# A change to a kernel

A Trainium2 kernel in raw Bass. Each change is traced through the code before it is run; then its result is given, and at the end why.

## The inputs

From the reference program:

~~~python
kernel_name = 'mk_adaln_d2_jaxref_r8_0104d7'
~~~

The reference program's inputs, by name, type and shape:

~~~text
L0_attn_x: float32 [8, 512, 128]
L0_attn_Wqkv: float32 [128, 384]
L0_attn_Wproj: float32 [128, 128]
L0_attn_bproj: float32 [128]
L0_attn_alpha: float32 [16]
L0_attn_beta: float32 [16]
L0_attn_gamma: float32 [16]
L0_attn_A: float32 [4, 16, 16]
L0_attn_Wphi1: float32 [4, 16, 8]
L0_attn_bphi1: float32 [4, 8]
L0_attn_Wphi2: float32 [4, 8, 2]
L0_attn_bphi2: float32 [4, 2]
L0_attn_Wpsi1: float32 [4, 16, 16]
L0_attn_bpsi1: float32 [4, 16]
L0_attn_ln_g: float32 [4, 16]
L0_attn_ln_b: float32 [4, 16]
L0_attn_Wpsi2: float32 [4, 16, 2]
L0_attn_bpsi2: float32 [4, 2]
L0_attn_mixing: float32 [4]
L0_attn_temp_scale: float32 []
L0_ffn_router_kernel_DE: float32 [128, 8]
L0_ffn_kernel_gating_EDF: float32 [8, 128, 256]
L0_ffn_kernel_up_EDF: float32 [8, 128, 256]
L0_ffn_kernel_down_EFD: float32 [8, 256, 128]
L0_c: float32 [8, 128]
L0_wmod: float32 [128, 768]
L1_attn_w_qkv: float32 [384, 128]
L1_attn_w_out: float32 [128, 128]
L1_attn_b_out: float32 [128]
L1_ffn_router_w: float32 [32, 128]
L1_ffn_router_bias: float32 [32]
L1_ffn_gate_w: float32 [32, 128, 128]
L1_ffn_up_w: float32 [32, 128, 128]
L1_ffn_down_w: float32 [32, 128, 128]
L1_ffn_sgate_w: float32 [512, 128]
L1_ffn_sup_w: float32 [512, 128]
L1_ffn_sdown_w: float32 [128, 512]
L1_c: float32 [8, 128]
L1_wmod: float32 [128, 768]
~~~

## The kernel

This version passes the check below. Parts that the changes do not touch are left out, as marked.

~~~python
from contextlib import ExitStack
import concourse.bass as bass
from concourse import mybir
F32 = mybir.dt.float32
F32R = mybir.dt.float32r
U32 = mybir.dt.uint32
ALU = mybir.AluOpType
ACT = mybir.ActivationFunctionType
AX = mybir.AxisListType
P = 128
NH = 16
HD = P // NH
HG = 4
NG = NH // HG
TOK = 512
NT = TOK // P
TEMPERATURE = 0.72
EPS = 1e-5
EXPERTS = [8, 32]
PER_EXPERT = [2, 1]
SHARED = [0, 4]
TOPK = [2, 4]
CHUNKS = [EXPERTS[l] * PER_EXPERT[l] + SHARED[l] for l in range(2)]
SHIFT_ROWS = 2
COPY0 = 8
M_SA, M_CA, M_GA, M_GAB, M_SB, M_CB, M_GB, M_PER = 0, 1, 2, 3, 4, 5, 6, 7
M_VAL = 14
# ... lines 28 to 43 stand in the diff
C_HEAD = 264
C_RQ, C_RK = 280, 296
C_RT = 312
C_BM = 440
C_IOTA = 504
C_SEL = 536
C_COLS = 568
# ... lines 51 to 55 left out
A_Q, A_K, A_V, A_O, A_COLS = 0, 512, 1024, 1152, 1280
def kernel_body(nc, xT, attw, alpha, beta, modw, consts, kaw, ffg, ffu, ffd0, ffg1, ffu1, ffd1,
                                 router0, router1, rbias, outT):
    NB = xT.shape[0]
    ctx = ExitStack()
    with ctx:
        def sb(name, shape, dt=F32):
# ... lines 63 to 75 stand in the diff
        rb = sb("rb", [P, EXPERTS[1]])
        MC = max(CHUNKS)
        whi = sb("whi", [P, 2, MC, P], F32R)
        wlo = sb("wlo", [P, 2, MC, P], F32R)
        wdn = sb("wdn", [P, MC, P])
        modb = sb("modb", [P, NB, M_COLS])
        mbn = sb("mbn", [P, 2])
# ... lines 83 to 86 left out
        msgn = sb("msgn", [P, 2, 2, NB])
        hsum = sb("hsum", [P, NB])
        kd = sb("kd", [P, 2, NB, NH])
        xn = sb("xn", [P, TOK])
        xa = sb("xa", [P, TOK])
        xe = sb("xe", [P, TOK])
        xc = sb("xc", [P, TOK])
        sq = sb("sq", [P, TOK])
# ... lines 95 to 101 stand in the diff
        pr = sb("pr", [P, P_TILES, TOK])
        stage = pr[:, :, :].rearrange("p a c -> p (a c)")
        alph = stage[:, 3 * TOK:4 * TOK]
        kw = xa[:, 0:K_COLS]
        kt = stage[:, 4 * TOK:4 * TOK + 14 * P].rearrange("p (a b) -> p a b", b=P)
        qst = sb("qst", [P, 3, TOK], F32R)
        kst = sb("kst", [P, 2, TOK])
        hit = sb("hit", [P, 2, TOK], F32R)
        kz = sb("kz", [P, KZ_SLOTS, HG, TOK], F32R)
        vx = sb("vx", [P, NT, NH, 32])
        mx = sb("mx", [P, NG, NT, HG])
# ... lines 113 to 122 left out
        r2 = sb("r2", [P, NT])
# ... lines 124 to 128 left out
        wd = sb("wd", [P, NT, P])
        c_in = sem("c_in")
        w_in = sem("w_in")
        g_in = sem("g_in")
# ... lines 133 to 135 left out
        pdve = sem("pdve")
        pact = sem("pact")
        ppe = sem("ppe")
        lmean = sem("lmean")
        lcent = sem("lcent")
        lsq = sem("lsq")
        lvar = sem("lvar")
        llog = sem("llog")
        lrs = sem("lrs")
        lnorm = sem("lnorm")
        lh = sem("lh")
        lsum = sem("lsum")
        scaled = sem("scaled")
        N_CONST = 9
        block = ctx.enter_context(nc.Block())
        PE_MOD, PE_QM, PE_QK, PE_P1, PE_AX, PE_PS, PE_MU, PE_VAR, PE_PH, PE_PSI, PE_KA = range(1, 12)
        ACT_SILU, ACT_ABS, ACT_PH1, ACT_VAR, ACT_RS, ACT_GELU = range(1, 7)
        D_HM, D_KD, D_QK, D_AX, D_PS, D_SQ, D_LNG, D_TERM, D_ALL = (
            PRE["hm"], PRE["kd"], PRE["qk"], PRE["ax"], PRE["psi"], PRE["sq"], PRE["lng"], PRE["term"], PRE["all"])
        def sems(l):
# ... lines 156 to 168 stand in the diff
        def pieces(l):
            return [(m, c0, min(PIECE, CHUNKS[l] - c0)) for m in range(2) for c0 in range(0, CHUNKS[l], PIECE)]
        def split_count(l, n):
            return l * len(pieces(0)) + n
        def staged(n):
            return ebuf[:, n % 4, :]
        srcx = [xT, x1T]
        dstx = [x1T, outT]
        STK = [("k", 0), ("q", 0), ("v", 0)] + [(w, t) for t in range(1, NG) for w in "kq"]
# ... lines 178 to 180 left out
        def at(b, per, k):
            reg, off = b
            return off * per + k if reg is None else reg * per + (off * per + k)
        def index(b):
            reg, off = b
            return off if reg is None else reg + off
        def is_batch(b, k):
            return b[0] is None and b[1] == k
# ... lines 189 to 294 stand in the diff
                    first = n == 0 and kind in ("k_mm", "k_hi", "k_lo", "q_mm", "q_hi", "q_lo", "v_mm", "v_copy")
                    if first or kind in N_KINDS:
                        ln, b = following
                    elif kind in X_KINDS:
                        ln, b = l, experts
                    else:
                        ln, b = l, attention
                    emit(ln, kind, n, b)
            phase(0, None, None, (0, (None, 0)))
            for l in range(2):
                phase(l, (None, 0), None, (l, (None, 1)), True)
                before(l, (None, 1))
                with eng.Fori(1, NB - 1) as i:
                    before(l, (i, 0))
                    phase(l, (i, 0), (i, -1), (l, (i, 1)))
                before(l, (None, NB - 1))
                phase(l, (None, NB - 1), (None, NB - 2), None)
                phase(l, None, (None, NB - 1), (1, (None, 0)) if l == 0 else None)
        @block.sync
        def _(sp):
            sp.dma_start(cst[:, :], consts).then_inc(c_in, 16)
            sp.dma_start(kw, kaw).then_inc(c_in, 16)
            for l in range(2):
                sp.dma_start(stage[:, l * 768:(l + 1) * 768], modw[l]).then_inc(c_in, 16)
            sp.dma_start(aw[:, :], attw[0]).then_inc(c_in, 16)
            sp.dma_start(alph, alpha.partition_broadcast(P)).then_inc(c_in, 16)
            sp.dma_start(bet[:, :], beta.partition_broadcast(P)).then_inc(c_in, 16)
            sp.dma_start(rw[0][:, :], router0).then_inc(c_in, 16)
            sp.dma_start(rw[1][:, :], router1).then_inc(c_in, 16)
            sp.dma_start(rb[:, :], rbias.partition_broadcast(P)).then_inc(w_in, 16)
            sp.dma_start(xn[:, :], xT[0, :, :]).then_inc(px_in, 16)
            with sp.Fori(1, NB) as i:
# ... lines 327 to 332 stand in the diff
                    sp.wait_ge(S[0]["x_out"], at(b, 16, 16))
                    sp.wait_ge(S[0]["cent0"], NB)
                sp.dma_start(xn[:, :], srcx[l][index(b), :, :]).then_inc(S[l]["xn_in"], 16)
            def load_attention(l, b):
                wait(sp, S[l]["xa1"], at(b, 1, 0))
                if l == 1:
                    sp.wait_ge(S[0]["x_out"], at(b, 16, 16))
                    sp.wait_ge(S[0]["xa1"], NB)
                sp.dma_start(xa[:, :], srcx[l][index(b), :, :]).then_inc(S[l]["xa_in"], 16)
# ... lines 342 to 376 stand in the diff
            s0.then_inc(zero_p, 1)
            nc.gpsimd.memset(vx[:, :, :, :], 0.0).then_inc(zero_p, 1)
            pool.wait_ge(zero_p, 2)
# ... lines 380 to 402 stand in the diff
            pe.wait_ge(c_in, 16 * N_CONST)
            pe.wait_ge(pact, ACT_SILU)
            for l in range(2):
                for j in range(6):
                    last = mm(ps[:, 0, (l * 6 + j) * NB:(l * 6 + j + 1) * NB],
                              stage[:, l * 768 + j * P:l * 768 + (j + 1) * P], sc[:, l, :], start=True, stop=True)
            last.then_inc(ppe, 1)
            def moments(i):
                pe.wait_ge(px_in, i * 16 + 16)
                wait(pe, lcent, i)
                mm(ps[:, 6, :], ones, xn[:, :], start=True, stop=True).then_inc(lmean, 1)
                pe.wait_ge(lsq, i + 1)
                wait(pe, llog, i)
                mm(ps[:, 7, :], ones, sq[:, :], start=True, stop=True).then_inc(lvar, 1)
# ... lines 417 to 419 left out
            pe.wait_ge(pdve, D_HM)
# ... lines 421 to 423 left out
            for n, c in enumerate((C_RQ, C_RK)):
                last = mm(ps[0:16, 2, 0:P], cst[:, c:c + 16], kd[:, n, :, :].rearrange("p a b -> p (a b)"),
# ... lines 426 to 443 left out
            misc = [S[0]["cent0"], 0]
            def take(semaphore, value):
                wait(pe, *misc)
                misc[:] = [semaphore, value]
            def emit(l, kind, n, b):
                s = S[l]
                E, NCH = EXPERTS[l], CHUNKS[l]
                EC = E * PER_EXPERT[l]
# ... lines 452 to 460 left out
                elif kind in ("var0", "var1"):
# ... lines 462 to 464 left out
                    mm(m, ones, sq[:, :], start=True, stop=True).then_inc(s["mom" + k], 1)
                elif kind in ("k_mm", "q_mm"):
# ... lines 467 to 471 left out
                    mm(m, aw[:, c:c + P], h[:, :], start=True, stop=True).then_inc(s["stk_mm"], 1)
                elif kind == "v_mm":
                    take(s["stk_r"], at(b, 9, STK.index(("v", 0)) + 1))
                    for q in range(NT):
                        last = mm(m[:, q * P:(q + 1) * P], h[:, q * P:(q + 1) * P], aw[:, A_V:A_V + P],
                                  start=True, stop=True)
                    last.then_inc(s["stk_mm"], 1)
                elif kind == "score":
                    t, q, j = n // GT, n % GT // HG, n % HG
# ... lines 481 to 488 stand in the diff
                    take(s["sh_r"], at(b, 4, n + 1))
                    for q in range(NT):
                        last = nc.tensor.transpose(m[:, q * P:(q + 1) * P], shc[:, q, :], ident)
                    last.then_inc(s["sh_mm"], 1)
                elif kind == "turned":
                    t, k, j = n // GT, n % GT // HG, n % HG
                    if n % GT == 0:
                        pe.wait_ge(s["sh_q"], at(b, 4, t + 1))
                    wait(pe, s["p_r"] if l == 0 else s["y_p"], at(b, NS, n - 1))
                    mm(ps[:, B_ST + n % 2, :], kz[:, t % KZ_SLOTS, j, k * P:(k + 1) * P], qst[:, Q_SLOT[t], :],
                       start=True, stop=True).then_inc(s["st_mm"], 1)
                elif kind == "pv":
                    t, k = n // NT, n % NT
                    pe.wait_ge(s["p_r"], at(b, NS, 4 * n + 4) if l == 0 else at(b, NS // 2, 2 * n + 2))
                    if k == 0:
                        wait(pe, s["o_c"], at(b, 4, t))
                    if n == 0:
                        pe.wait_ge(s["stk_r"], at(b, 9, STK.index(("v", 0)) + 1))
                    for j in range(HG):
                        last = mm(ps[32 * j:32 * j + 32, B_PV, :], vx[:, k, HG * t + j, :],
                                  pr[:, (4 * n + j) % P_TILES, :], start=(k == 0), stop=(k == NT - 1))
                    last.then_inc(s["pv"], 1)
                elif kind == "sums_tr":
                    pe.wait_ge(s["o_c"], at(b, 4, n + 1))
                    take(s["o_n"], at(b, 4, n + 1))
                    for q in range(NT):
                        last = nc.tensor.transpose(m[:, q * P:(q + 1) * P], o[:, q * P:(q + 1) * P], ident)
                    last.then_inc(s["o_tr"], 1)
                elif kind == "a_tr":
                    pe.wait_ge(s["o_n"], at(b, 4, 4))
                    take(s["a_ev"], at(b, 1, 1))
                    for q in range(NT):
                        last = nc.tensor.transpose(m[:, q * P:(q + 1) * P], a[:, q, :], ident)
                    last.then_inc(s["a_tr"], 1)
                elif kind == "proj":
                    take(s["xa1"], at(b, 1, 1))
                    mm(m, aw[:, A_O:A_O + P], o[:, :], start=True, stop=True).then_inc(s["proj"], 1)
                elif kind == "route_mm":
                    pe.wait_ge(s["hr1"], at(b, 1, 1))
                    take(s["rt_d"], at(b, RT_N[l], 1))
                    for q in range(NT):
                        last = mm(m[:, q * E:(q + 1) * E], h1[:, q * P:(q + 1) * P], rw[l][:, :],
                                  start=True, stop=True)
                    last.then_inc(s["rt_mm"], 1)
                elif kind == "w_tr":
                    pe.wait_ge(s["w_c"], at(b, 1, 1))
                    take(s["w_r"], at(b, 1, 1))
                    for q in range(NT):
                        last = nc.tensor.transpose(m[:, q * P:(q + 1) * P], wd[:, q, :], ident)
                    last.then_inc(s["w_tr"], 1)
                elif kind in ("gate", "up"):
                    g = kind == "gate"
# ... lines 541 to 556 stand in the diff
                    mm(bank, whi[:, w, n, :], hhi[:, :], start=False, stop=True).then_inc(s["g_mm" if g else "u_mm"], 1)
                elif kind == "down":
                    pe.wait_ge(s["h_r"], at(b, NCH, n + 1))
                    mm(ps[:, B_ACC, :], wdn[:, n, :], hid[:, n % 2, :], start=(n == 0), stop=(n == NCH - 1))\
                        .then_inc(s["dn"], 1)
            def before(l, b):
                misc[:] = [S[l]["xa1"], at(b, 1, 0)]
                if is_batch(b, 1):
                    pe.wait_ge(wsp, split_count(l, len(pieces(l))))
                    pe.wait_ge(wspd, split_count(l, len(pieces(l))))
                    pe.wait_ge(g_in, 16 * (l + 1))
            pe.wait_ge(pdve, D_ALL)
            phases(pe, emit, before)
        @block.scalar
        def _(act):
            act.preload_act_table_set("silu_and_others")
# ... lines 573 to 576 left out
            for g in range(2):
                last = nc.scalar.activation(mabs[:, :, g, :],
                                            ps[:, 0, 0:12 * NB].rearrange("p (a b c) -> p a b c", a=2, b=6)[
                                                :, :, 2 + 3 * g, :], ACT.Abs)
            last.then_inc(pact, 1)
# ... lines 582 to 599 left out
            def emit(l, kind, n, b):
                s = S[l]
                E, NCH = EXPERTS[l], CHUNKS[l]
# ... lines 603 to 647 left out
                elif kind == "a_copy":
# ... lines 649 to 653 left out
                    else:
                        nc.scalar.activation(o[:, :], m, ACT.Copy).then_inc(s["a_ev"], 1)
                elif kind == "split":
                    w, c0, k = pieces(l)[n]
                    act.wait_ge(wstg[n % 4], 16 * (split_count(l, n) // 4) + 16)
                    nc.scalar.activation(whi[:, w, c0:c0 + k, :].rearrange("p a b -> p (a b)"), staged(n),
                                         ACT.Copy).then_inc(wsp, 1)
                elif kind == "h_hi":
                    act.wait_ge(s["norm1"], at(b, 1, 1))
                    act.wait_ge(s["mbxr"], at(b, 1, 1))
                    o0 = l * M_PER + M_SB
                    nc.scalar.activation(hhi[:, :], xc[:, :], ACT.Identity, scale=mbx[:, o0 + 1:o0 + 2],
                                         bias=mbx[:, o0:o0 + 1]).then_inc(s["hhir"], 1)
                elif kind == "route_exp" or (kind == "route_exp2" and l == 0):
                    act.wait_ge(s["rt_d"], at(b, RT_N[l], RT_EXP if kind == "route_exp" else RT_EXP2))
# ... lines 669 to 684 stand in the diff
                        nc.scalar.activation(v, v, ACT.Exp, scale=-1.0).then_inc(s["sil_r"], 1)
            act.wait_ge(pdve, D_ALL)
            phases(act, emit, lambda l, b: None)
        @block.vector
        def _(dve):
            ve = nc.vector
            count = [0]
            def link(ins, name=None):
                count[0] += 1
                ins.then_inc(pdve, 1)
                dve.wait_ge(pdve, count[0])
# ... lines 696 to 702 stand in the diff
            dve.wait_ge(pact, ACT_ABS)
            for l in range(2):
                mp = ps[:, 0, l * 6 * NB:(l + 1) * 6 * NB].rearrange("p (a b) -> p b a", a=6)
                for g in range(2):
                    o0 = l * M_PER + (M_SA if g == 0 else M_SB)
                    link(ve.tensor_copy(modb[:, :, o0], mp[:, :, 3 * g]))
                    link(ve.tensor_scalar(modb[:, :, o0 + 1], mp[:, :, 3 * g + 1], 1.0, None, ALU.add))
# ... lines 710 to 716 left out
            def normed(i):
                dve.wait_ge(lmean, i + 1)
                wait(dve, lh, 2 * i)
                ve.tensor_tensor(xc[:, :], xn[:, :], ps[:, 6, :], ALU.subtract).then_inc(lcent, 1)
# ... lines 721 to 734 left out
            link(ve.tensor_scalar(hsum[:, :], hsum[:, :], 1.0 / TOK, None, ALU.mult), "hm")
# ... lines 736 to 742 left out
            link(ve.tensor_copy(kt[0:16, 0, :], ps[0:16, 2, 0:P]), "qk")
            dve.wait_ge(ppe, PE_AX)
            link(ve.tensor_copy(kt[0:64, 1, :], ps[0:64, 4, 0:P]), "ax")
            dve.wait_ge(ppe, PE_PS)
            link(ve.tensor_scalar(kt[0:64, 2, :], ps[0:64, 5, 0:P], kw[0:64, K_BS1:K_BS1 + 1], None, ALU.add), "psi")
            dve.wait_ge(ppe, PE_MU)
            link(ve.tensor_tensor(kt[0:64, 3, :], kt[0:64, 2, :], ps[0:64, 4, 0:P], ALU.subtract))
            link(ve.tensor_tensor(kt[0:64, 4, :], kt[0:64, 3, :], kt[0:64, 3, :], ALU.mult), "sq")
# ... lines 751 to 771 left out
            def emit(l, kind, n, b):
                s = S[l]
                E, NCH = EXPERTS[l], CHUNKS[l]
                EC = E * PER_EXPERT[l]
                m = ps[:, B_MISC, :]
                def bc(t):
                    return t.unsqueeze(2).to_broadcast([P, NT, E])
                le, ee, re, me = lg[:, :, 0:E], ex[:, :, 0:E], rsc[:, :, 0:E], msk[:, :, 0:E]
                K = TOPK[l]
# ... lines 781 to 809 left out
                    ve.tensor_tensor(hlo[:, :], h1, hhi[:, :].bitcast(F32), ALU.subtract).then_inc(s["hlor"], 1)
                elif kind == "k_lo":
                    p = STK_K[n]
                    dve.wait_ge(s["stk_t"], at(b, 8, SPLITS.index(p) + 1))
                    wait(dve, s["kzr"], at(b, 16, 4 * n - 4))
                    ve.scalar_tensor_tensor(out=kst[:, n % 2, :], in0=m, scalar=cst[:, C_ONE2:C_ONE2 + 1],
                                            in1=hit[:, 0, :].bitcast(F32), op0=ALU.add, op1=ALU.subtract)\
                        .then_inc(s["stk_r"], 1)
                elif kind == "q_lo":
                    p = STK_Q[n]
                    dve.wait_ge(s["stk_t"], at(b, 8, SPLITS.index(p) + 1))
                    wait(dve, s["st_mm"], at(b, NS, GT if n == NG - 1 else 0))
                    ve.tensor_tensor(qst[:, Q_SLOT[n], :], m, hit[:, 1, :].bitcast(F32), ALU.subtract)\
                        .then_inc(s["stk_r"], 1)
                elif kind == "v_copy":
                    dve.wait_ge(s["stk_mm"], at(b, 9, STK.index(("v", 0)) + 1))
                    wait(dve, s["pv"], at(b, 16, 0))
                    ve.tensor_copy(vx[:, :, :, 0:HD], m.rearrange("p (a b c) -> p a b c", a=NT, b=NH))\
                        .then_inc(s["stk_r"], 1)
# ... lines 829 to 835 stand in the diff
                        bg = bet[:, HG * t:HG * t + HG].unsqueeze(1).to_broadcast([P, NT, HG])
                        if l == 0:
                            ve.tensor_tensor(mxb[:, :, :], mx[:, t, :, :], bg, ALU.add).then_inc(s["sh_b"], 1)
                        else:
                            ve.tensor_scalar(mxb[:, :, :], mx[:, t, :, :], 1.0, None, ALU.add).then_inc(s["sh_b"], 1)
                        dve.wait_ge(s["sh_b"], at(b, 4, t + 1))
                        wait(dve, s["sh_mm"], at(b, 4, t))
                        for r in range(SHIFT_ROWS):
                            if l == 0:
                                last = ve.tensor_tensor(cols[:, :, :, r], bg, mxb[:, :, :], ALU.subtract)
                            else:
                                last = ve.tensor_scalar(cols[:, :, :, r], mxb[:, :, :], -1.0, None, ALU.mult)
                        last.then_inc(s["sh_c"], 1)
                elif kind == "shift_lo":
                    dve.wait_ge(s["sh_t"], at(b, 4, n + 1))
                    ve.tensor_tensor(shr[:, :], m, shr[:, :].bitcast(F32), ALU.subtract).then_inc(s["sh_r"], 1)
                elif kind == "cubic":
                    dve.wait_ge(s["sq_p"], at(b, NS, n + 1))
# ... lines 854 to 879 left out
                elif kind == "split":
                    w, c0, k = pieces(l)[n]
# ... lines 882 to 900 left out
                elif kind == "route3":
                    dve.nop(nofuse=True)
                    for q in range(NT):
                        last = ve.max(top[:, q, :], rsc[:, q, 0:E])
                    rt(s, l, b, 7, last)
                    dve.nop(nofuse=True)
                    for q in range(NT):
                        last = ve.max_index(topi[:, q, :], top[:, q, :], rsc[:, q, 0:E])
                    rt(s, l, b, 8, last)
                    rt(s, l, b, 9, ve.tensor_copy(topf[:, :, :], topi[:, :, :]))
                elif kind == "route4":
                    iota = cst[:, C_IOTA:C_IOTA + E]
                    for q in range(NT):
                        last = ve.tensor_tensor(eq[:, q, 0:E, 0:K], iota.unsqueeze(2).to_broadcast([P, E, K]),
# ... lines 915 to 921 left out
                elif kind == "route5":
                    if l == 0:
                        dve.wait_ge(s["rt_e"], at(b, 2, 2))
                        rt(s, l, b, 13, ve.tensor_tensor(re, ee, me, ALU.mult))
                    rt(s, l, b, 14 - l, ve.tensor_reduce(r1[:, :], re, AX.X, ALU.add))
                    if l == 0:
                        rt(s, l, b, 15, ve.tensor_scalar(r1[:, :], r1[:, :], 2.0, None, ALU.mult))
# ... lines 929 to 959 stand in the diff
                    ve.scalar_tensor_tensor(out=xe[:, :], in0=ps[:, B_ACC, :], scalar=mbx[:, g0:g0 + 1],
                                            in1=xe[:, :], op0=ALU.mult, op1=ALU.add).then_inc(s["xf"], 1)
            phases(dve, emit, lambda l, b: None)
# ... lines 963 to 969 stand in the diff
    z["xT"] = x.transpose(0, 2, 1)
    def stack(w):
        s = np.zeros((P, NG, HG, 32), np.float32)
        v = w.reshape(P, NG, HG, HD)
        for r in range(3):
            s[:, :, :, COPY0 + HD * r:COPY0 + HD * (r + 1)] = v
# ... lines 976 to 1058 left out
~~~

## The check

Each version is built for the chip and then run in the instruction-level simulator with its race detector on. The run must end, and the outputs must be finite and agree with the reference within bounds. A version can fail by a data race, a semaphore race, a deadlock, NaN or inf, wrong values, a read of memory that it has not written, or a refusal by the build. The simulator fills memory that was never written with NaN and refuses most reads of bytes that still belong to an earlier tile.

## Change 1, to the kernel above

~~~diff
--- before.py
+++ after.py
@@ -28,16 +28,24 @@
 M_COLS = 16
 GT = NT * HG
 NS = NG * GT
-TLAG = GT + 6
-PV_LAG = [2, 3]
+TLAG = [GT + 6, GT + 6]
+PV_LAG = [2, 4]
+AFTER = [1, 1]
 P_TILES = 8
 KZ_SLOTS = 3
 Q_SLOT = [0, 1, 2, 0]
 CHUNK_STEP = [4, 2]
-CHUNK0 = 16
-LAST_SLOT = 97
+CHUNK0 = 18
+LAGS = [{"spread": 0, "gate": 0, "silu": 1, "weigh": 1, "up": 2, "hidden": 3, "down": 5},
+        {"spread": 0, "gate": 0, "silu": 1, "weigh": 1, "up": 2, "hidden": 3, "down": 4}]
+ORDER = [["load_attention", "load_next", "k_hi", "q_hi", "shift_hi", "sums", "a_copy", "w_hi", "cubic", "score",
+          "turned", "recip", "split", "hidden", "silu", "weigh", "gate", "up", "down", "pv", "k_lo", "q_lo",
+          "shift_lo", "heads", "v_copy", "centre0", "centre1", "rstd0", "norm0", "rstd1", "norm1", "h_hi", "h_lo",
+          "route1", "route_exp", "route2", "route3", "route4", "route_exp2", "route5", "result", "add", "spread",
+          "k_mm", "q_mm", "v_mm", "shift_tr", "sums_tr", "a_tr", "proj", "mean0", "var0", "mean1", "var1",
+          "route_mm", "w_tr"]] * 2
 X_KINDS = ("mean1", "centre1", "var1", "rstd1", "norm1", "h_hi", "h_lo", "route_mm", "route1", "route2", "route3",
-           "route4", "route5", "route_exp", "route_exp2", "w_tr", "w_hi", "w_lo", "gate", "silu", "up", "hidden",
+           "route4", "route5", "route_exp", "route_exp2", "w_tr", "w_hi", "spread", "gate", "silu", "weigh", "up", "hidden",
            "down", "result")
 C_ID, C_ONES = 0, 128
 C_LOQ, C_LOK, C_LOS, C_LOW, C_ONE2 = 256, 257, 258, 259, 260
@@ -63,13 +71,15 @@
             return ctx.enter_context(nc.sbuf_tensor(name, shape, dt))
         def sem(name):
             return ctx.enter_context(nc.semaphore(name))
+        w_rows = nc.dram_tensor("w_rows", [2, NB, max(EXPERTS), TOK], F32, kind="Internal").ap()
         x1T = nc.dram_tensor("x1T", [NB, P, TOK], F32, kind="Internal").ap()
         ps = ctx.enter_context(nc.psum_tensor("ps", [P, 8, TOK], F32))
-        B_S, B_ST, B_PV, B_MISC, B_G, B_U, B_ACC = 0, 1, 3, 4, 5, 6, 7
+        B_S = [[0, 1], [0]]
+        B_ST, B_PV, B_MISC, B_ACC = 2, 4, 5, 7
+        B_G, B_U = [6, 1], [6, 6]
         cst = sb("cst", [P, C_COLS])
         ident = cst[:, C_ID:C_ID + P]
         ones = cst[:, C_ONES:C_ONES + P]
-        selr = sb("selr", [P, 32], F32R)
         aw = sb("aw", [P, A_COLS])
         bet = sb("bet", [P, NH])
         rw = [sb(f"rw{l}", [P, EXPERTS[l]]) for l in range(2)]
@@ -95,7 +105,8 @@
         h = sb("h", [P, TOK])
         hhi = sb("hhi", [P, TOK], F32R)
         hlo = sb("hlo", [P, TOK], F32R)
-        wst = sb("wst", [P, TOK], F32R)
+        wt = sb("wt", [32, TOK])
+        wbr = sb("wbr", [P, 2, TOK])
         ebuf = sb("ebuf", [P, 4, TOK])
         sil, hid = ebuf[:, 0:2, :], ebuf[:, 2:4, :]
         h1 = ebuf[:, 3, :]
@@ -156,13 +167,14 @@
             names = ("xn_in xa_in x_out mbnr mbar mbxr mom0 cent0 sqd0 logv0 rstd0 norm0 hr0 "
                      "mom1 cent1 sqd1 logv1 rstd1 norm1 hr1 stk_mm stk_t stk_r kzr s_mm s_red "
                      "sh_b sh_c sh_mm sh_t sh_r sh_q st_mm p_r pv o_c o_tr o_rc o_n a_tr a_ev proj xa1 xa2 "
-                     "hhir hlor rt_mm rt_d rt_e w_c w_tr w_t w_r wb g_mm u_mm sil_r a_r t_r h_r dn xf").split()
+                     "hhir hlor rt_mm rt_d rt_e w_c w_tr w_r w_out g_mm u_mm sil_r a_r t_r h_r dn xf").split()
             if l == 1:
                 names += ["sq_p", "y_p", "ln_p", "e_r", "l_r"]
             return {n: sem(f"{n}{l}") for n in names}
         S = [sems(0), sems(1)]
         wsp = sem("wsp")
         wspd = sem("wspd")
+        wb_in = [sem(f"wb_in{n}") for n in range(2)]
         wstg = [sem(f"wstg{n}") for n in range(4)]
         ffw = [(ffg, ffu, ffd0), (ffg1, ffu1, ffd1)]
         PIECE = 4
@@ -189,106 +201,57 @@
         def wait(eng, semaphore, value):
             if not isinstance(value, int) or value > 0:
                 eng.wait_ge(semaphore, value)
+        def stacked(t, w, slot):
+            return [(slot, w + "_mm", t), (slot + 1, w + "_hi", t), (slot + 1, w + "_lo", t)]
         def slots(l, attention, experts, following, weights):
             EC, NCH, STEP = EXPERTS[l] * PER_EXPERT[l], CHUNKS[l], CHUNK_STEP[l]
-            for g in range(LAST_SLOT + 1):
-                chunk = {lag: (g - CHUNK0 - lag) // STEP for lag in range(4)
-                         if experts and g >= CHUNK0 + lag and (g - CHUNK0 - lag) % STEP == 0
-                         and (g - CHUNK0 - lag) // STEP < NCH}
-                u = g - TLAG
-                if attention:
-                    for t in range(NG):
-                        if t >= 1 and g == GT * t - 9:
-                            yield "k_hi", t
-                        if t >= 1 and g == GT * t - 7:
-                            yield "q_hi", t
-                        if g == GT * t + 19:
-                            yield "shift_hi", t
-                        if g == GT * t + 40 + l:
-                            yield "sums", t
-                    if g == 95:
-                        yield "a_copy", 0
-                if following and g in (87, 89):
-                    yield "k_hi" if g == 87 else "q_hi", 0
-                if experts and g == 17:
-                    yield "w_hi", 0
-                if attention:
-                    if l == 1 and 1 <= u <= NS:
-                        yield "cubic", u - 1
-                    if g < NS:
-                        yield "score", g
-                    if 0 <= u < NS:
-                        yield "turned", u
-                    if l == 1 and u >= 3 and u % 2 and (u - 3) // 2 < NS // 2:
-                        yield "recip", (u - 3) // 2
-                if weights and g >= 3 and (g - 3) % 4 == 0 and (g - 3) // 4 < len(pieces(l)):
-                    yield "split", (g - 3) // 4
-                if 2 in chunk:
-                    yield "hidden", chunk[2]
-                if 3 in chunk:
-                    yield "down", chunk[3]
-                if 1 in chunk:
-                    yield "silu", chunk[1]
-                if 0 in chunk:
-                    yield "gate", chunk[0]
-                v = u - 5 - l
-                if attention and v >= 0 and v % 4 == 0 and v // 4 < NG * NT:
-                    yield "pv", v // 4
-                if attention:
-                    for t in range(NG):
-                        if t >= 1 and g == GT * t - 9:
-                            yield "k_lo", t
-                        if t >= 1 and g == GT * t - 7:
-                            yield "q_lo", t
-                        if g == GT * t + 19:
-                            yield "shift_lo", t
-                        if g == GT * t + 43:
-                            yield "heads", t
-                if following:
-                    if g == 69:
-                        yield "centre0", 0
-                    if g == 73:
-                        yield "rstd0", 0
-                    if g == 75:
-                        yield "norm0", 0
-                    if g in (87, 89):
-                        yield "k_lo" if g == 87 else "q_lo", 0
-                    if g == 93:
-                        yield "v_copy", 0
-                if experts:
-                    for slot, kind in ((1, "centre1"), (5, "rstd1"), (6, "norm1"), (7, "h_hi"), (8, "h_lo"),
-                                       (11, "route1"), (12, "route_exp"), (12, "route2"), (13, "route3"),
-                                       (14, "route4"), (15, "route_exp2"), (15, "route5"), (17, "w_lo"),
-                                       (CHUNK0 + STEP * (NCH - 1) + 5, "result")):
-                        if g == slot:
-                            yield kind, 0
-                if attention and g == 97:
-                    yield "add", 0
-                if attention:
-                    for t in range(NG):
-                        if t >= 1 and g == GT * t - 10:
-                            yield "k_mm", t
-                        if t >= 1 and g == GT * t - 8:
-                            yield "q_mm", t
-                        if g == GT * t + 18:
-                            yield "shift_tr", t
-                        if g == GT * t + 42:
-                            yield "sums_tr", t
-                    if g == 94:
-                        yield "a_tr", 0
-                    if g == 96:
-                        yield "proj", 0
-                if following:
-                    for slot, kind in ((68, "mean0"), (72, "var0"), (86, "k_mm"), (88, "q_mm"), (92, "v_mm")):
-                        if g == slot:
-                            yield kind, 0
-                if experts:
-                    for slot, kind in ((0, "mean1"), (4, "var1"), (10, "route_mm"), (16, "w_tr")):
-                        if g == slot:
-                            yield kind, 0
-                if 1 in chunk:
-                    yield "up", chunk[1]
-        N_KINDS = ("mean0", "centre0", "var0", "rstd0", "norm0")
+            pv0 = TLAG[l] + PV_LAG[l] + HG - 1
+            end = AFTER[l] + pv0 + 4 * (NG * NT - 1)
+            once = []
+            if attention:
+                once += [(0, "load_attention", 0)]
+                for t in range(NG):
+                    if t >= 1:
+                        once += stacked(t, "k", GT * t - 10) + stacked(t, "q", GT * t - 8)
+                    once += [(GT * t + 18, "shift_tr", t), (GT * t + 19, "shift_hi", t), (GT * t + 19, "shift_lo", t)]
+                    s = pv0 + GT * t + 4 * (NT - 1) + AFTER[l]
+                    s2 = s + (s + 1) % 2 + 1
+                    once += [(s, "sums", t), (s2, "sums_tr", t), (s2 + 1, "heads", t)]
+                e = end + end % 2 + 4
+                once += [(e, "a_tr", 0), (e + 1, "a_copy", 0), (e + 2, "proj", 0), (e + 3, "add", 0)]
+            if following:
+                k0 = TLAG[l] + NS
+                once += [(40 if attention or experts else 0, "load_next", 0), (68, "mean0", 0), (69, "centre0", 0),
+                         (72, "var0", 0), (73, "rstd0", 0), (75, "norm0", 0)]
+                once += stacked(0, "k", k0) + stacked(0, "q", k0 + 2) + [(end + end % 2 + 8, "v_mm", 0), (end + end % 2 + 9, "v_copy", 0)]
+            if experts:
+                once += [(0, "mean1", 0), (1, "centre1", 0), (4, "var1", 0), (5, "rstd1", 0), (6, "norm1", 0),
+                         (7, "h_hi", 0), (8, "h_lo", 0), (10, "route_mm", 0), (11, "route1", 0), (12, "route_exp", 0),
+                         (12, "route2", 0), (13, "route3", 0), (14, "route4", 0), (15, "route_exp2", 0),
+                         (15, "route5", 0), (16, "w_tr", 0), (17, "w_hi", 0),
+                         (CHUNK0 + STEP * (NCH - 1) + LAGS[l]["down"] + 2, "result", 0)]
+                for c in range(NCH):
+                    for kind, lag in LAGS[l].items():
+                        if kind == "spread":
+                            if c < EC and c % PER_EXPERT[l] == 0:
+                                once += [(CHUNK0 + STEP * c + lag, kind, c // PER_EXPERT[l])]
+                        elif kind != "weigh" or c < EC:
+                            once += [(CHUNK0 + STEP * c + lag, kind, c)]
+            if attention:
+                for n in range(NS):
+                    once += [(n, "score", n), (TLAG[l] + n, "turned", n)]
+                    if l == 1:
+                        once += [(TLAG[l] + n + 1, "cubic", n)]
+                        if n % 2:
+                            once += [(TLAG[l] + n + 2, "recip", n // 2)]
+                for n in range(NG * NT):
+                    once += [(pv0 + 4 * n, "pv", n)]
+            if weights:
+                once += [(3 + 4 * n, "split", n) for n in range(len(pieces(l)))]
+            once.sort(key=lambda e: (e[0], ORDER[l].index(e[1]), e[2]))
+            for _, kind, n in once:
+                yield kind, n
+        N_KINDS = ("load_next", "mean0", "centre0", "var0", "rstd0", "norm0")
         def phases(eng, emit, before):
             def phase(l, attention, experts, following, weights=False):
                 for kind, n in slots(l, attention, experts, following, weights):
@@ -327,6 +290,14 @@
                 sp.wait_ge(lcent, i)
                 sp.dma_start(xn[:, :], xT[i, :, :]).then_inc(px_in, 16)
             sp.wait_ge(lcent, NB)
+            def route(l, b):
+                sp.wait_ge(S[l]["w_r"], at(b, 1, 1))
+                sp.dma_start(w_rows[l, index(b), 0:EXPERTS[l], :], wt[0:EXPERTS[l], :]).then_inc(S[l]["w_out"], 16)
+                sp.wait_ge(S[l]["w_out"], at(b, 16, 16))
+            def spread(l, b, e):
+                if e >= 2:
+                    sp.wait_ge(S[l]["t_r"], at(b, EXPERTS[l] * PER_EXPERT[l], (e - 1) * PER_EXPERT[l]))
+                sp.dma_start(wbr[:, e % 2, :], w_rows[l, index(b), e, :].partition_broadcast(P))                    .then_inc(wb_in[e % 2], 16)
             def load_next(l, b):
                 wait(sp, S[l]["cent0"], at(b, 1, 0))
                 if l == 1:
@@ -342,35 +313,36 @@
             def store(l, b):
                 sp.wait_ge(S[l]["xf"], at(b, 1, 1))
                 sp.dma_start(dstx[l][index(b), :, :], xe[:, :]).then_inc(S[l]["x_out"], 16)
-            load_next(0, (None, 0))
-            for l in range(2):
-                s = S[l]
-                if l == 0:
-                    sp.wait_ge(pdve, D_ALL)
-                load_attention(l, (None, 0))
-                load_next(l, (None, 1))
-                if l == 1:
-                    sp.wait_ge(S[0]["dn"], NB * CHUNKS[0])
-                    sp.wait_ge(S[0]["h_r"], NB * CHUNKS[0])
-                for n, (m, c0, k) in enumerate(pieces(l)):
+            def emit(l, kind, n, b):
+                if kind == "load_next":
+                    load_next(l, b)
+                elif kind == "load_attention":
+                    if l == 0 and is_batch(b, 0):
+                        sp.wait_ge(pdve, D_ALL)
+                    load_attention(l, b)
+                elif kind == "w_hi":
+                    route(l, b)
+                elif kind == "spread":
+                    spread(l, b, n)
+                elif kind == "result":
+                    store(l, b)
+                elif kind == "split":
+                    if n == 0:
+                        if l == 1:
+                            sp.wait_ge(S[0]["dn"], NB * CHUNKS[0])
+                            sp.wait_ge(S[0]["h_r"], NB * CHUNKS[0])
+                        sp.dma_start(wdn[:, 0:CHUNKS[l], :].rearrange("p a b -> p (a b)"), ffw[l][2])                            .then_inc(g_in, 16)
+                    w, c0, k = pieces(l)[n]
                     if n >= 4:
                         sp.wait_ge(wsp, split_count(l, n - 3))
                         sp.wait_ge(wspd, split_count(l, n - 3))
-                    sp.dma_start(staged(n), ffw[l][m][:, c0 * P:(c0 + k) * P]).then_inc(wstg[n % 4], 16)
-                    if n == 3:
-                        sp.dma_start(wdn[:, 0:CHUNKS[l], :].rearrange("p a b -> p (a b)"), ffw[l][2]).then_inc(g_in, 16)
-                with sp.Fori(1, NB - 1) as i:
-                    load_attention(l, (i, 0))
-                    load_next(l, (i, 1))
-                    store(l, (i, -1))
-                load_attention(l, (None, NB - 1))
-                store(l, (None, NB - 2))
-                if l == 0:
-                    sp.wait_ge(s["proj"], NB)
+                    sp.dma_start(staged(n), ffw[l][w][:, c0 * P:(c0 + k) * P]).then_inc(wstg[n % 4], 16)
+                elif kind == "add" and l == 0 and is_batch(b, NB - 1):
+                    sp.wait_ge(S[0]["proj"], NB)
                     sp.dma_start(aw[:, :], attw[1]).then_inc(w_in, 16)
-                    load_next(1, (None, 0))
-                store(l, (None, NB - 1))
-                sp.wait_ge(s["x_out"], NB * 16)
+            phases(sp, emit, lambda l, b: None)
+            for l in range(2):
+                sp.wait_ge(S[l]["x_out"], NB * 16)
         @block.gpsimd
         def _(pool):
             s0 = nc.gpsimd.memset(kz[:, :, :, :].bitcast(F32).rearrange("p a b c -> p (a b c)"), 0.0)
@@ -380,23 +352,43 @@
             nc.gpsimd.memset(vx[:, :, :, HD:HD + 1], 1.0).then_inc(ones_set, 1)
             nc.gpsimd.memset(shc[:, :, :], 0.0).then_inc(ones_set, 1)
             nc.gpsimd.memset(wd[:, :, :], 0.0).then_inc(ones_set, 1)
+            full = [None, 0]
+            quad = [None, 0]
+            def after(last):
+                if last[0] is not None:
+                    pool.wait_ge(*last)
+                    last[0] = None
             def emit(l, kind, n, b):
                 s = S[l]
                 if kind == "k_lo":
-                    wait(pool, s["sh_q"], at(b, 4, max(n - 1, 0)))
+                    after(full)
                     pool.wait_ge(s["stk_r"], at(b, 9, STK_K[n] + 1))
                     wait(pool, s["st_mm"], at(b, NS, GT if n == KZ_SLOTS else 0))
                     pool.nop(nofuse=True)
                     for j in range(HG):
                         q = slice(32 * j, 32 * j + 32)
                         nc.gpsimd.tensor_copy(kz[q, n % KZ_SLOTS, j, :], kst[q, n % 2, :]).then_inc(s["kzr"], 1)
+                    quad[:] = [s["kzr"], at(b, 16, 4 * n + 4)]
                 elif kind == "shift_lo":
-                    pool.wait_ge(s["kzr"], at(b, 16, 4 * min(n + 2, NG)))
+                    after(quad)
                     pool.wait_ge(s["sh_r"], at(b, 4, n + 1))
                     q = Q_SLOT[n]
                     nc.gpsimd.tensor_tensor(qst[:, q, :], qst[:, q, :].bitcast(F32), shr[:, :].bitcast(F32),
                                             ALU.add).then_inc(s["sh_q"], 1)
-            phases(pool, emit, lambda l, b: None)
+                    full[:] = [s["sh_q"], at(b, 4, n + 1)]
+                elif kind == "weigh":
+                    EC = EXPERTS[l] * PER_EXPERT[l]
+                    after(quad)
+                    pool.wait_ge(s["a_r"], at(b, CHUNKS[l], n + 1))
+                    e = n // PER_EXPERT[l]
+                    pool.wait_ge(wb_in[e % 2], at(b, 8 * EXPERTS[l], 8 * NB * EXPERTS[0] * l + 16 * (e // 2) + 16))
+                    v = sil[:, n % 2, :]
+                    nc.gpsimd.tensor_tensor(v, v, wbr[:, e % 2, :], ALU.mult).then_inc(s["t_r"], 1)
+                    full[:] = [s["t_r"], at(b, EC, n + 1)]
+            def before(l, b):
+                full[0] = None
+                quad[:] = [S[l]["kzr"], at(b, 16, 4)]
+            phases(pool, emit, before)
         @block.tensor
         def _(pe):
             mm = nc.tensor.matmul
@@ -481,8 +473,8 @@
                     if n % GT == 0:
                         pe.wait_ge(s["kzr"], at(b, 16, 4 * t + 4))
                         pe.wait_ge(s["stk_r"], at(b, 9, STK_Q[t] + 1))
-                    wait(pe, s["s_red"], at(b, NS, n))
-                    mm(ps[:, B_S, :], qst[:, Q_SLOT[t], q * P:(q + 1) * P], kz[:, t % KZ_SLOTS, j, :],
+                    wait(pe, s["s_red"], at(b, NS, n + 1 - len(B_S[l])))
+                    mm(ps[:, B_S[l][n % len(B_S[l])], :], qst[:, Q_SLOT[t], q * P:(q + 1) * P], kz[:, t % KZ_SLOTS, j, :],
                        start=True, stop=True).then_inc(s["s_mm"], 1)
                 elif kind == "shift_tr":
                     pe.wait_ge(s["sh_c"], at(b, 4, n + 1))
@@ -541,16 +533,11 @@
                     if g and n == 0:
                         pe.wait_ge(s["hhir"], at(b, 1, 1))
                         pe.wait_ge(s["hlor"], at(b, 1, 1))
-                    if not g and n < EC:
-                        if n == 0:
-                            pe.wait_ge(s["w_r"], at(b, 1, 1))
-                        take(s["t_r"], at(b, EC, n + 1))
-                        e = n // PER_EXPERT[l]
-                        mm(m, selr[:, e:e + 1].to_broadcast([P, P]), wst[:, :], start=True, stop=True)\
-                            .then_inc(s["wb"], 1)
-                    if n >= 1:
-                        pe.wait_ge(s["a_r" if g else "h_r"], at(b, NCH, n))
-                    bank = ps[:, B_G if g else B_U, :]
+                    if l == 0 and not g:
+                        pe.wait_ge(s["a_r"], at(b, NCH, n + 1))
+                    elif n >= 1:
+                        pe.wait_ge(s["a_r" if l == 1 and g else "h_r"], at(b, NCH, n))
+                    bank = ps[:, B_G[l] if g else B_U[l], :]
                     w = 0 if g else 1
                     mm(bank, wlo[:, w, n, :], hhi[:, :], start=True, stop=False)
                     mm(bank, whi[:, w, n, :], hlo[:, :], start=False, stop=False)
@@ -669,16 +656,16 @@
                     nc.scalar.activation(ex[:, :, 0:E], lg[:, :, 0:E], ACT.Exp).then_inc(s["rt_e"], 1)
                 elif kind == "w_hi":
                     act.wait_ge(s["w_tr"], at(b, 1, 1))
-                    nc.scalar.activation(wst[:, :], m, ACT.Copy, scale=cst[:, C_LOW:C_LOW + 1]).then_inc(s["w_t"], 1)
+                    nc.scalar.activation(wt[:, :], m[0:32, :], ACT.Copy).then_inc(s["w_r"], 1)
                 elif kind == "gate":
                     act.wait_ge(s["g_mm"], at(b, NCH, n + 1))
                     if n >= 2:
                         act.wait_ge(s["h_r"], at(b, NCH, n - 1))
                     v = sil[:, n % 2, :]
                     if l == 0:
-                        nc.scalar.activation(v, ps[:, B_G, :], ACT.Tanh, scale=0.5).then_inc(s["sil_r"], 1)
+                        nc.scalar.activation(v, ps[:, B_G[l], :], ACT.Tanh, scale=0.5).then_inc(s["sil_r"], 1)
                     else:
-                        nc.scalar.activation(v, ps[:, B_G, :], ACT.Exp, scale=-1.0).then_inc(s["e_r"], 1)
+                        nc.scalar.activation(v, ps[:, B_G[l], :], ACT.Exp, scale=-1.0).then_inc(s["e_r"], 1)
                         act.wait_ge(s["e_r"], at(b, NCH, n + 1))
                         nc.scalar.activation(v, v, ACT.Ln, bias=1.0).then_inc(s["l_r"], 1)
                         act.wait_ge(s["l_r"], at(b, NCH, n + 1))
@@ -696,7 +683,6 @@
                 if name:
                     assert PRE[name] == count[0], (name, count[0])
             dve.wait_ge(c_in, 16 * N_CONST)
-            link(ve.tensor_copy(selr[:, :], cst[:, C_SEL:C_SEL + 32]))
             link(ve.scalar_tensor_tensor(out=aw[:, A_Q:A_Q + 512], in0=aw[:, A_Q:A_Q + 512],
                                          scalar=float(HD) ** -0.5 / TEMPERATURE, in1=alph,
                                          op0=ALU.mult, op1=ALU.mult))
@@ -829,7 +815,7 @@
                 elif kind == "score":
                     t, q, j = n // GT, n % GT // HG, n % HG
                     dve.wait_ge(s["s_mm"], at(b, NS, n + 1))
-                    ve.tensor_reduce(mx[:, t, q, j:j + 1], ps[:, B_S, :], AX.X, ALU.max).then_inc(s["s_red"], 1)
+                    ve.tensor_reduce(mx[:, t, q, j:j + 1], ps[:, B_S[l][n % len(B_S[l])], :], AX.X, ALU.max).then_inc(s["s_red"], 1)
                     if n % GT == GT - 1:
                         dve.wait_ge(s["s_red"], at(b, NS, n + 1))
                         cols = shc[:, :, :].rearrange("p a (j r) -> p a j r", r=32)[:, :, :, 0:SHIFT_ROWS]
@@ -929,31 +915,25 @@
                     else:
                         rt(s, l, b, 14, ve.tensor_scalar(r1[:, :], r1[:, :], 1e-12, None, ALU.max))
                     rt(s, l, b, RT_N[l], ve.reciprocal(r2[:, :], r1[:, :]))
-                    for r in range(2):
-                        last = ve.tensor_tensor(wd[:, :, 32 * r:32 * r + E], re, bc(r2[:, :]), ALU.mult)
-                    last.then_inc(s["w_c"], 1)
-                elif kind == "w_lo":
-                    dve.wait_ge(s["w_t"], at(b, 1, 1))
-                    ve.tensor_tensor(wst[:, :], m, wst[:, :].bitcast(F32), ALU.subtract).then_inc(s["w_r"], 1)
+                    ve.tensor_tensor(wd[:, :, 0:E], re, bc(r2[:, :]), ALU.mult).then_inc(s["w_c"], 1)
                 elif kind == "silu":
                     dve.wait_ge(s["sil_r"], at(b, NCH, n + 1))
                     v = sil[:, n % 2, :]
                     if l == 0:
-                        ve.scalar_tensor_tensor(out=v, in0=v, scalar=1.0, in1=ps[:, B_G, :], op0=ALU.add,
+                        ve.scalar_tensor_tensor(out=v, in0=v, scalar=1.0, in1=ps[:, B_G[l], :], op0=ALU.add,
                                                 op1=ALU.mult).then_inc(s["a_r"], 1)
                     else:
-                        ve.tensor_tensor(v, v, ps[:, B_G, :], ALU.mult).then_inc(s["a_r"], 1)
+                        ve.tensor_tensor(v, v, ps[:, B_G[l], :], ALU.mult).then_inc(s["a_r"], 1)
                 elif kind == "hidden":
                     v = sil[:, n % 2, :]
-                    dve.wait_ge(s["a_r"], at(b, NCH, n + 1))
                     if n < EC:
-                        dve.wait_ge(s["wb"], at(b, EC, n + 1))
-                        ve.tensor_tensor(v, v, m, ALU.mult).then_inc(s["t_r"], 1)
                         dve.wait_ge(s["t_r"], at(b, EC, n + 1))
+                    else:
+                        dve.wait_ge(s["a_r"], at(b, NCH, n + 1))
                     dve.wait_ge(s["u_mm"], at(b, NCH, n + 1))
                     if n >= 2:
                         dve.wait_ge(s["dn"], at(b, NCH, n - 1))
-                    ve.tensor_tensor(hid[:, n % 2, :], v, ps[:, B_U, :], ALU.mult).then_inc(s["h_r"], 1)
+                    ve.tensor_tensor(hid[:, n % 2, :], v, ps[:, B_U[l], :], ALU.mult).then_inc(s["h_r"], 1)
                 elif kind == "result":
                     dve.wait_ge(s["dn"], at(b, NCH, NCH))
                     g0 = l * M_PER + M_GB
@@ -963,7 +943,7 @@
 RT_N = [16, 15]
 RT_EXP = 3
 RT_EXP2 = 12
-PRE = {"hm": 25, "kd": 27, "qk": 28, "ax": 29, "psi": 30, "sq": 32, "lng": 34, "term": 37, "all": 40}
+PRE = {"hm": 24, "kd": 26, "qk": 27, "ax": 28, "psi": 29, "sq": 31, "lng": 33, "term": 36, "all": 39}
 def layouts(np, d):
     z = {}
     x = d["L0_attn_x"]
~~~

### Trace

1. Hunks in order.
- Constants: `TLAG`, `PV_LAG`, `AFTER`, `CHUNK0=18`, `LAGS`, `ORDER`; `w_lo` leaves `X_KINDS`; `spread` and `weigh` join.
- Allocation: DRAM `w_rows`; banks S `[[0,1],[0]]`, ST 2-3, PV 4, MISC 5, G `[6,1]`, U `[6,6]`, ACC 7; `selr` and `wst` go; `wt` and `wbr` come.
- Semaphores: `w_t` and `wb` go; `w_out` and `wb_in[2]` come.
- `slots` becomes a sorted list.
- SP: `route`, `spread`, and a phase-driven `emit`; the layer-end `x_out` wait moves to the kernel's end.
- Pool: `full`/`quad` tracking and `weigh`.
- PE: score alternates banks; `up` loses its broadcast matmul; gate/up waits change.
- ACT: `w_hi` writes `wt`.
- DVE: `selr` link removed, `wd` written once, `w_lo` removed, `hidden` waits `t_r`. `PRE` drops by one.

2. Slot arithmetic. Layer 0: pv0 = 22+2+3 = 27, end = 88, e = 92. Layer 1: pv0 = 29, end = 90, e = 94. The MISC writers in layer 0 stand at 0,4,6,8,10,16,18,22,24,34,38,40,42,50,58,66,68,72,74,86,88,90,92,94,96. In layer 1 sums_tr moves to 44,60,76,92, a_tr to 94, proj to 96, v_mm to 98. All are distinct and even, with consumers one slot later. `take` makes each writer wait for the last consumer. `w_tr` registers `w_r`, which ACT now raises when its read of `m` ends, so bank 5 stays guarded.

3. Score banks. Layer 0 waits `s_red` at n-1: n=0 none, n=1 gives 0, n=2 gives 1, so bank 0's first read is done. n=63 waits 62. In batch b, n=0 waits 64b-1, which covers score 62, the last user of bank 0. Layer 1 waits n. Its first score has no such wait, but its K/Q inputs come through DVE work issued after the layer 0 reductions, which DVE itself waited for at `n % GT == GT - 1`.

4. Can gate and up share bank 6 in layer 0? Up n waits `a_r` n+1: tanh and silu have both read it. Gate n waits `h_r` n: hidden n-1 has read U. For n=0 the `hhir` chain passes through DVE after the last hidden. In layer 1 gate uses bank 1 and waits `a_r` n; up waits `h_r` n. Scores then use bank 0 only, and layer 0 scores ended a phase earlier. No two engines meet in a bank.

5. Deadlock in layer 1, chunk c. Slot 18+2c: gate c, up c-1, down c-2. Slot 19+2c: hidden c-1, silu c, weigh c. Gate c needs silu c-1 (slot 17+2c). Up c-1 needs hidden c-2 (slot 17+2c). Hidden c-1 needs up c-1 and weigh c-1. Spread e at 18+2e needs `t_r` e-1, that is weigh e-2 at 15+2e. Every wait points backwards. Last chunk: down 35 at 92, result 94, add 97. In layer 0 down 15 is at 83, result 85, add 95.

6. Attention pacing in layer 1: pv m stands at 29+4m and needs recip 2m+1 at 27+4m. Tile 8+4m of `pr` is reused from slot 30+4m. Turned 10+4m at 32+4m comes after pv m. Sums t is at 42+16t and the next pv at 45+16t. The exact `pr` guard is left out, but these slots give it no cycle.

7. `wbr` and its semaphore. Spread e≥2 waits `(e-1)*PER_EXPERT`, all chunks through expert e-2. Layer 0, e=2: 2 chunks; e=7: 12. Layer 1, e=31: 30. For e=0 and 1 of the next batch, `w_r` follows DVE route work issued after hidden, which waited `t_r`. Each `wb_in` gains 8E per batch: 64, then 256, with base 64·NB for layer 1. `8 * NB * EXPERTS[0] * l` matches. Per the Trainium skill's page on DMA, with two DMAs in flight sharing a semaphore a wait for the first one's count can pass before it has fully landed; e+2 is issued only after weigh e consumed e, so one is in flight.

8. `wt`: all 32 rows are written by ACT from a full transpose of zero-filled `wd`. SP waits `w_r`, stores, waits `w_out`, then reads `w_rows`. DRAM write before read is closed by `sp.wait_ge(S[l]["w_out"], at(b, 16, 16))`. The next ACT write of `wt` follows `wb_in`, `t_r`, `h_r`, so the store has read it.

9. Pool cores. The Trainium skill's GPSIMD reference says consecutive Pool instructions are no barrier between cores. `after(full)` guards k_lo and `after(quad)` guards full-width work. At a phase start the last Pool work is k_lo 0 (slot 87, after weigh at 81 at the latest), so `before` restoring `quad` to kzr 16b+4 and `full` to None is right for the first, middle and last trips. The first phase inherits the same pair from Python. `weigh` has only SBUF operands, legal there.

10. SP splits: piece n≥4 waits split n-4. Layer 1 piece 0 waits all `dn` and `h_r`; wstg index 8 gives 48, matching two earlier loads per slot. `wdn` is overwritten after the same waits. `aw` is reloaded after `proj` NB, with no following work in that phase.

11. The moved wait. Before, SP waited S[0] `x_out` NB·16 before loading layer 1 attention. Now `load_attention(1, 0)` waits only 16. Can add of layer 1, batch 0 write `xe` while store (0, NB-1) reads it? SP later waits 32 at slot 40; nothing printed reaches NB·16 by slot 97. The wait in front of the `xe` write is in left-out lines. The layer 1 loads carry their own S[0] guards, but that does not close this. It stays an open possibility.

12. `PRE`: one link removed before "hm", every value down by one, "all" 39. Consistent.

13. Space: `wt` 2048 + `wbr` 4096 − `wst` 2048 − `selr` 128 = +3968 bytes. Printed large tiles: whi+wlo 73728, wdn 18432, kz 24576, pr 16384, vx 8192, ebuf 8192, qst 6144, kst and hit 8192, xn to sq 10240, h/hhi/hlo 6144, wt/wbr 6144, cst 2272, aw 5120, wd 2048: 195808. Left-out tiles stop an exact total; it is near the limit of about 208 KiB but nothing shows it exceeded.

14. Weighing. Banks, counts, slot order and the new DRAM path close. Residual risks are `xe` at the layer change, a possible data race, and space. The riskiest new access is the broadcast read of `w_rows` into `wbr`, closed by the `w_out` wait and the `t_r` wait in `spread`. The forecast is a pass, with moderate doubt.

Verdict before the run: it passes the check (chance of passing: 62 in 100).

### Result

The version failed with a data race.

~~~text
PsumBankConflict: PSUM bank conflict (core 0): DVE READ(ps) and the earlier PE WRITE(ps) both use PSUM bank 5, partitions 0-31, and nothing orders them: the earlier instruction is PE instruction #293 and engine DVE is only synchronized with PE instructions through #291.
Prior Instruction I-2180 :  PE Matmult wait:S[xa10]>=R[PE_PE_phases_fori_2157_i_snap_2160] out=[dt.float32@ps_set+2560:[[4096, 128], [1, 512]]] in=[dt.float32@xe_set:[[512, 128], [1, 512]], dt.float32@cst_set+128:[[568, 128], [1, 128]]] start_tensor_calc=True stop_tensor_calc=True tile_size=(128, 128) tile_position=(0, 0)  update:S[mom10]++1
Current Instruction I-10106 : DVE TensorCopy wait:S[pv0]>=16 out=[dt.float32@vx_set:[[2048, 128], [32, 64], [1, 8]]] in=[dt.float32@ps_set+2560:[[4096, 128], [1, 512]]]  update:S[stk_r0]++1
~~~

## Trying a fix

The PE matmul #293, which waits for `xa10` and raises `mom10`, is `mean1` of batch 0 in the loop's first trip. The DVE TensorCopy, which waits for `pv0` >= 16 and raises `stk_r0`, is `v_copy` of batch 1. Both use bank 5, `B_MISC`. The change puts layer 0's `proj` at 94, `add` at 95, `v_mm` at 96 and `v_copy` at 97; before it, `proj` at 96 came last. `before` on the PE still resets `misc` to `xa1`, so `mean1` can overwrite the bank during `v_copy`. Layer 1 has the same order, 96 to 99. The repair here names `v_copy`'s count, 9b + 3 of `stk_r`. `before` serves every such boundary in both layers; elsewhere `misc` carries over. The `xa1` wait stays.

~~~diff
--- before.py
+++ after.py
@@ -548,5 +548,6 @@
                         .then_inc(s["dn"], 1)
             def before(l, b):
-                misc[:] = [S[l]["xa1"], at(b, 1, 0)]
+                wait(pe, S[l]["xa1"], at(b, 1, 0))
+                misc[:] = [S[l]["stk_r"], at(b, 9, STK.index(("v", 0)) + 1)]
                 if is_batch(b, 1):
                     pe.wait_ge(wsp, split_count(l, len(pieces(l))))
~~~

`mean1` now waits until `v_copy` of the attention batch has read bank 5. The next `stk_r` increment needs `k_mm` 1 at slot 6, behind that wait on the PE, so the count is safe. Both waits name work of the preceding phase, so no cycle arises, and no space is added. The run stopped in the first loop trip, so most expert work and layer 1, including the open `xe` question of step 11, may hide another fault. Chance of passing: 62 in 100.

The patched version passed the check.

The run confirms the cause and the count 9b + 3; the patched version was not run on a chip. The patch cures the fault and gives up the overlap of `mean1` with `v_copy`, which was the fault itself. The added `xa1` wait orders nothing new: `v_mm` in the preceding phase already took that count, so naming `stk_r` in `misc` is the part that cures. The run did not test the two lines apart.

## Why change 1 failed

The deciding rule comes from the message and from the Trainium skill's PSUM page: two engines may not use one bank and quadrant at once. The earlier kernel had `v_mm` at slot 92 and `v_copy` at 93, ahead of `proj` and `add`, so `xa1` really marked the last reader. A chip would be harmed: `mean1` can overwrite V before it is copied, and overlap raises `PSUM_COLLISION` with wrong reads.

The trace in hindsight. Step 2 went wrong: "`take` makes each writer wait for the last consumer". That holds only while `misc` is carried on, or is reset to the count of the reader that is last. The step had the new slots of `v_mm` right in both layers, yet never followed `misc` across the phase boundary, where the printed `before` of the PE resets it. Comparing that reset with the new last reader of the bank would have shown the fault. Step 9 examined the Pool's new `before` and its restored state, but no step did the same for the PE's unchanged one. Step 14's "Banks, counts, slot order and the new DRAM path close" was false for that reason.

Step 11 left a possible race on `xe` open. The patched version leaves those waits as they were and ran clean in the simulator. The space worry of step 13 did not stop the build.

To carry over. When a change reorders the users of a shared PSUM bank, and a tracker of its last reader is reset at a phase or loop boundary, check that the hard-coded reset still names the reader that is now last, or a count that is reached only after that reader is done.
